# A change to a kernel

A Trainium2 kernel in raw Bass. Each change is traced through the code before it is run; then its result is given, and at the end why.

## The inputs

From the reference program:

~~~python
kernel_name = 'mk_adaln_d1_jaxref_r4_bb4f68'
~~~

The reference program's inputs, by name, type and shape:

~~~text
L0_attn_x: float32 [8, 2048, 256]
L0_attn_Wq: float32 [256, 1024]
L0_attn_Wk: float32 [256, 1024]
L0_attn_Wv: float32 [256, 1024]
L0_attn_Wo: float32 [1024, 256]
L0_attn_Wa: float32 [256, 16]
L0_attn_ba: float32 [16]
L0_ffn_gate_W: float32 [256, 8]
L0_ffn_gate_b: float32 [8]
L0_ffn_expert_W: float32 [8, 256, 256]
L0_ffn_expert_b: float32 [8, 256]
L0_c: float32 [8, 256]
L0_wmod: float32 [256, 1536]
~~~

## The kernel

This version passes the check below. Parts that the changes do not touch are left out, as marked.

~~~python
import concourse.bass as bass
from concourse import mybir
from contextlib import ExitStack
F32 = mybir.dt.float32
F32R = mybir.dt.float32r
ALU = mybir.AluOpType
ACT = mybir.ActivationFunctionType
AX_X = mybir.AxisListType.X
BATCH, SEQ, D = 8, 2048, 256
HEADS, DH = 16, 64
P_DIM = HEADS * DH
EXPERTS = 8
LN_EPS = 1e-5
DEN_EPS = 1e-6
# ... lines 15 to 19 left out
CH = 128
HALF = CH // 2
SLICE = CH // 4
NCH = 4
GT = CH * NCH
NG = BATCH * SEQ // GT
GPB = SEQ // GT
KT = D // 128
PAIRS = HEADS // 2
PT = P_DIM // 128
VW = DH + 1
LO = 32
ROWS = LO + HEADS
ROWS_A = 64
def after(eng, sem, count):
    if isinstance(count, int) and count <= 0:
        return
    eng.wait_ge(sem, count)
def exists(T):
    return not isinstance(T, int) or 0 <= T < NG
def leads(T):
    return isinstance(T, int) and T == -1
# ... lines 42 to 50 stand in the diff
def batch_row(T):
    b = T // GPB if isinstance(T, int) else T >> (GPB.bit_length() - 1)
    return b if isinstance(b, int) else b.with_bounds(min_val=0, max_val=BATCH - 1)
def attention_steps(eng, step):
    for T in (-1, 0, 1):
# ... lines 56 to 61 left out
    for T in (NG - 2, NG - 1):
# ... lines 63 to 68 left out
    for T in range(GPB):
# ... lines 70 to 73 left out
    for T in range(NG - GPB, NG):
        group(T, T % GPB)
def adaln_block(nc, x, Wq, Wk, Wv, Wo, Wa, ba, gate_W, gate_b, expert_W, expert_b, c, wmod, out):
    tokens = x.rearrange("b (g c p) d -> (b g) p c d", p=CH, c=NCH)
    out_tokens = out.rearrange("b (g c p) d -> (b g) p c d", p=CH, c=NCH)
    x1_dram = nc.dram_tensor("x1_dram", [NG, CH, NCH, D], F32, kind="Internal").ap()
    gates_dram = nc.dram_tensor("gates_dram", [2, BATCH, D], F32, kind="Internal").ap()
# ... lines 81 to 87 stand in the diff
    with ExitStack() as ctx:
        def sb(name, shape, dt=F32):
            return ctx.enter_context(nc.sbuf_tensor(name, shape, dt))
        def sem(name):
            return ctx.enter_context(nc.semaphore(name))
        w_names = ["wq", "wk", "wv"]
        w_hi = {n: sb(n + "_hi", [128, KT, P_DIM], F32R) for n in w_names}
        w_lo = {n: sb(n + "_lo", [128, KT, P_DIM], F32R) for n in w_names}
        wo_hi, wo_lo = (sb("wo_" + h, [128, PT, D], F32R) for h in ("hi", "lo"))
        wa = sb("wa", [128, KT, HEADS])
# ... lines 98 to 105 stand in the diff
        half_neg = sb("half_neg", [128, NCH])
        silu_t = sb("silu_t", [128, KT, BATCH])
        x_in = sb("x_in", [128, NCH, D])
# ... lines 109 to 115 left out
        h_hi = [sb(f"h_hi{i}", [128, KT, GT], F32R) for i in range(2)]
        h_lo = [sb(f"h_lo{i}", [128, KT, GT], F32R) for i in range(2)]
        v_sb = sb("v_sb", [128, NCH, HEADS, VW])
# ... lines 119 to 148 stand in the diff
        silu_e = sem("silu_e"); silu_step = sem("silu_step"); silu_ps = sem("silu_ps"); siluT_ready = sem("siluT_ready")
        mod_ps = sem("mod_ps"); mod_ready = sem("mod_ready"); gates_step = sem("gates_step")
        gates_stored = sem("gates_stored"); ga_loaded = sem("ga_loaded"); ba_ready = sem("ba_ready")
        x_loaded = sem("x_loaded"); res_loaded = sem("res_loaded"); x1_stored = sem("x1_stored")
        ln_step = sem("ln_step"); var_ready = sem("var_ready"); rstd_ready = sem("rstd_ready"); xn_ready = sem("xn_ready")
        hT_ps = sem("hT_ps"); h32_ready = sem("h32_ready"); h_hi_ready = sem("h_hi_ready"); h_lo_ready = sem("h_lo_ready")
        z_ps = sem("z_ps"); zb_ready = sem("zb_ready"); z_exp = sem("z_exp"); a_step = sem("a_step"); a_split = sem("a_split"); a_ready = sem("a_ready")
        arow_ps = sem("arow_ps"); az_ready = sem("az_ready")
        lam_step = sem("lam_step"); lam_hi_ready = sem("lam_hi_ready"); lam_ready = sem("lam_ready")
        v_ps = sem("v_ps"); v_ready = sem("v_ready")
        wo_ps = sem("wo_ps"); wo_scaled = sem("wo_scaled"); x1_ready = sem("x1_ready")
        stats_seen = sem("stats_seen")
        q_ps = sem("q_ps"); q_exp = sem("q_exp"); q_neg = sem("q_neg"); q_pos = sem("q_pos"); q_ready = sem("q_ready")
        k_ps = sem("k_ps"); k_exp = sem("k_exp"); k_neg = sem("k_neg"); k_pos = sem("k_pos"); k_ready = sem("k_ready")
        abc_ps = sem("abc_ps"); decay_ready = sem("decay_ready")
        lam_ps = sem("lam_ps"); qs_ready = sem("qs_ready"); lam_end_ready = sem("lam_end_ready")
        s_ps = sem("s_ps"); p_ready = sem("p_ready")
        ktr_ps = sem("ktr_ps"); kd_ready = sem("kd_ready")
        u_ps = sem("u_ps"); state_step = sem("state_step"); entry_clamped = sem("entry_clamped")
        num_ps = sem("num_ps"); den_step = sem("den_step"); o_ready = sem("o_ready")
        oT_ps = sem("oT_ps"); oT_hi_ready = sem("oT_hi_ready"); oT_lo_ready = sem("oT_lo_ready")
# ... lines 170 to 177 stand in the diff
                 (Wk, w_hi["wk"], w_lo["wk"], p_flat[:, 0:W]),
                 (Wo[0:P_DIM // 2], wo_hi[:, 0:PT // 2, :], wo_lo[:, 0:PT // 2, :], wide(x_res[:, :, :], "c d")),
                 (Wo[P_DIM // 2:], wo_hi[:, PT // 2:, :], wo_lo[:, PT // 2:, :], wide(qs_sb[:, :, :], "a n"))]
# ... lines 181 to 186 left out
        def _(sp):
            wm = wmod.rearrange("(k p) n -> p k n", p=128)
            sp.dma_start(c_sb, c).then_inc(small_loaded, 16)
            sp.dma_start(ba2[:, :], ba.partition_broadcast(128)).then_inc(small_loaded, 16)
# ... lines 191 to 197 stand in the diff
                rows = src.rearrange("(k p) n -> p k n", p=128)
                sp.dma_start(raw.rearrange("p (k n) -> p k n", n=src.shape[1]), rows).then_inc(w_loaded[n], 16)
            sp.wait_ge(gates_step, 4)
            sp.dma_start(gates_dram.rearrange("s b d -> b s d"), gates).then_inc(gates_stored, 16)
            sp.wait_ge(gates_stored, 16)
            sp.dma_start(ga[:, :, :], gates_dram[0].partition_broadcast(128)).then_inc(ga_loaded, 16)
            def step(T, s, u):
# ... lines 205 to 208 left out
                if u == 0 and exists(T):
                    if isinstance(T, int) and T == 0:
                        sp.wait_ge(lo_split, WO0 + 1)
# ... lines 212 to 221 left out
        def _(pool):
# ... lines 223 to 252 left out
            def lam_low(T):
                pool.wait_ge(lam_hi_ready, T + 1)
                hi, lo = (lam[at:at + HEADS, :, :].rearrange("r c i -> r (c i)") for at in (0, LO))
                pool.tensor_tensor(lo, lam_row[:, :], hi.bitcast(F32), ALU.subtract).then_inc(lam_ready, 1)
            def add_residual(T, j):
                if j == 0:
                    pool.wait_ge(res_loaded, (T + 1) * 16)
                pool.wait_ge(wo_scaled, T * 2 + j + 1)
                rows = x_res[:, 2 * j:2 * j + 2, :]
                pool.tensor_tensor(rows, rows, xn[:, 2 * j:2 * j + 2, :], ALU.add).then_inc(x1_ready, 1)
# ... lines 263 to 290 stand in the diff
            act.wait_ge(small_loaded, 16 * SMALL)
            act.activation(c_e, c_sb, ACT.Exp, scale=-1.0).then_inc(silu_e, 1)
            def split_weight(n):
                _, hi, _, raw = big_w[n]
                act.wait_ge(w_loaded[n], 16)
                act.activation(wide(hi[:, :, :], "k n"), raw, ACT.Copy).then_inc(hi_split, 1)
            def v_out(T, half, ch):
                act.wait_ge(v_ps, T * 8 + half * NCH + ch + 1)
                hs = half * (HEADS // 2)
                act.activation(v_sb[:, ch, hs:hs + HEADS // 2, 0:DH],
                               DENSE[:, :].rearrange("p (h d) -> p h d", d=DH), ACT.Copy).then_inc(v_ready, 1)
            def h_out(T, s, kt):
# ... lines 303 to 306 left out
                act.activation(h32[:, kt, :], DENSE[:, :], ACT.Identity, bias=mod[:, 0, kt, bass.ds(b, 1)],
                               scale=mod[:, 1, kt, bass.ds(b, 1)]).then_inc(h32_ready, 1)
                act.wait_ge(h32_ready, T * 2 + kt + 1)
                act.activation(h_hi[s][:, kt, :], h32[:, kt, :], ACT.Copy).then_inc(h_hi_ready, 1)
            def dense_out(T, s, u, part):
                job, of, so, k = dense_at(T, s, u, part)
                if job == "v":
                    v_out(of, k // NCH, k % NCH)
                if job == "h":
                    h_out(of, so, k)
# ... lines 317 to 354 stand in the diff
                dense_out(T, s, u, 1)
                if leads(T):
                    for n in SPLIT_AT.get(u, ()):
                        split_weight(n)
                if exists(T):
                    n = T * PAIRS + u
                    act.wait_ge(oT_ps, n + 1)
                    act.activation(oT_hi[:, u, :], K[:, :], ACT.Copy).then_inc(oT_hi_ready, 1)
# ... lines 363 to 369 left out
        def _(pe):
            pe.wait_ge(consts_ready, 8)
            pe.wait_ge(silu_step, 3)
            for kt in range(KT):
                mm = pe.transpose(DENSE[:, kt * BATCH:(kt + 1) * BATCH], c_e[:, kt * 128:(kt + 1) * 128],
# ... lines 375 to 392 stand in the diff
            def three_pass(dst, pairs):
                last = len(pairs) - 1
                for n, (s_hi, s_lo, m_hi, m_lo) in enumerate(pairs):
                    pe.matmul(dst, s_hi, m_hi, start=(n == 0), stop=False)
                    pe.matmul(dst, s_hi, m_lo, start=False, stop=False)
                    mm = pe.matmul(dst, s_lo, m_hi, start=False, stop=(n == last))
                return mm
            def project(Tn, sn, p, w, dst, done):
                h, l = h_hi[sn], h_lo[sn]
                cols = slice(p * 128, (p + 1) * 128)
# ... lines 403 to 410 stand in the diff
                for ch in range(NCH):
                    mm = pe.transpose(DENSE[:, ch * CH:(ch + 1) * CH], xn[:, ch, kt * 128:(kt + 1) * 128], ident[:, :])
# ... lines 413 to 418 stand in the diff
                            mm = pe.matmul(DENSE[at:at + SLICE, ch * HEADS:(ch + 1) * HEADS],
                                           h32[:, kt, ch * CH + at:ch * CH + at + SLICE], wa[:, kt, :],
                                           start=(kt == 0), stop=(kt == KT - 1))
# ... lines 422 to 428 stand in the diff
                mm.then_inc(arow_ps, 1)
# ... lines 430 to 445 stand in the diff
                    pe.wait_ge(lo_split, WV + 1)
                pe.wait_ge(h_lo_ready, T * 2 + 2)
                tok = slice(ch * CH, (ch + 1) * CH)
                cols = slice(half * 512, (half + 1) * 512)
                three_pass(DENSE[:, :], [(h_hi[s][:, kt, tok], h_lo[s][:, kt, tok], w_hi["wv"][:, kt, cols],
# ... lines 451 to 457 stand in the diff
                else:
                    pe.wait_ge(wo_scaled, T * 2 + 1)
                for i in range(2):
                    tok = slice((2 * j + i) * CH, (2 * j + i + 1) * CH)
                    mm = three_pass(DENSE[:, i * D:(i + 1) * D],
                                    [(oT_hi[:, pt, tok], oT_lo[:, pt, tok], wo_hi[:, pt, :], wo_lo[:, pt, :])
                                     for pt in range(PT)])
                mm.then_inc(wo_ps, 1)
            def dense_job(T, s, u, part):
                job, of, so, k = dense_at(T, s, u, part)
                if job == "wo":
                    wo_job(of, k)
                if job == "v":
                    v_job(of, so, k // NCH, k % NCH)
                if job == "h":
                    h_job(of, k)
                if job == "z":
                    z_job(of)
                if job == "a":
                    arow_job(of)
            def step(T, s, u):
                n = T * PAIRS + u
# ... lines 480 to 572 stand in the diff
            dve.wait_ge(silu_e, 1)
            dve.tensor_scalar(c_e, c_e, 1.0, None, ALU.add).then_inc(silu_step, 1)
            dve.wait_ge(silu_step, 1)
            dve.reciprocal(c_e, c_e).then_inc(silu_step, 1)
            dve.wait_ge(silu_step, 2)
            dve.tensor_tensor(c_e, c_e, c_sb, ALU.mult).then_inc(silu_step, 1)
            dve.tensor_scalar(ba2[:, :], ba2[:, :], DECAY_BIAS_SHIFT, None, ALU.add).then_inc(ba_ready, 1)
            dve.wait_ge(silu_ps, 1)
# ... lines 581 to 588 stand in the diff
                dve.wait_ge(hi_split, n + 1)
                dve.tensor_tensor(wide(lo[:, :, :], "k n"), raw, wide(hi[:, :, :], "k n").bitcast(F32), ALU.subtract)\
                   .then_inc(lo_split, 1)
            def wo_out(T, s, j):
# ... lines 593 to 598 left out
                dve.tensor_tensor(xn[:, 2 * j:2 * j + 2, :], DENSE[:, :].rearrange("p (c d) -> p c d", d=D), gb,
                                  ALU.mult).then_inc(wo_scaled, 1)
# ... lines 601 to 623 left out
            def sigmoid_step(T, k):
                a, hi, lo = (a_cols[:, :, at:at + HEADS] for at in (ROWS_A, 0, LO))
                if k == 0:
                    dve.wait_ge(z_exp, T + 1)
                    dve.tensor_scalar(a_tok[:, :, :], a_tok[:, :, :], 1.0, None, ALU.add).then_inc(a_step, 1)
                if k == 1:
                    after(dve, arow_ps, T)
                    dve.wait_ge(a_step, T * 3 + 1)
                    dve.reciprocal(a.bitcast(F32), a_tok[:, :, :]).then_inc(a_step, 1)
                if k == 2:
                    dve.wait_ge(a_step, T * 3 + 2)
                    dve.tensor_copy(hi, a.bitcast(F32)).then_inc(a_step, 1)
                if k == 3:
                    dve.wait_ge(a_step, T * 3 + 3)
                    dve.tensor_tensor(lo, a.bitcast(F32), hi.bitcast(F32), ALU.subtract).then_inc(a_split, 1)
                if k == 4:
                    dve.wait_ge(a_split, T + 1)
                    dve.memset(a_cols[0:1, :, 0:ROWS].bitcast(F32), 0.0).then_inc(a_ready, 1)
            def decay_products(T):
                dve.wait_ge(arow_ps, T + 1)
                after(dve, lam_ready, T)
                for ch in range(NCH):
                    tok = slice(ch * CH, (ch + 1) * CH)
                    dve.tensor_tensor_scan(lam_row[:, tok], DENSE[ROWS_A:ROWS_A + HEADS, tok], zero_row[:, :], 1.0,
                                           ALU.mult, ALU.add).then_inc(lam_step, 1)
            def dense_out(T, s, u, part):
                job, of, so, k = dense_at(T, s, u, part)
                if job == "wo":
                    wo_out(of, so, k)
                if job == "z":
# ... lines 654 to 724 stand in the diff
                                    Q[:, :].rearrange("p (c i) -> p c i", i=CH)[:, :, CH - 1:CH]).then_inc(lam_end_ready, 1)
# ... lines 726 to 736 stand in the diff
                if exists(T):
# ... lines 738 to 743 stand in the diff
            mods = SA[:, 0:MOD_A * KT * BATCH].rearrange("p (m k b) -> p m k b", k=KT, b=BATCH)
            for m in range(MOD_A):
                dve.tensor_scalar(mod[:, m, :, :], mods[:, m, :, :], float(m % 2), None, ALU.add)\
                   .then_inc(mod_ready, 1)
            g_ps = SB[0:BATCH, :].rearrange("b (s d) -> b s d", s=2)
            dve.tensor_scalar(gates_sign, g_ps, 0.0, 2.0, ALU.is_ge, ALU.mult).then_inc(gates_step, 1)
            dve.tensor_scalar(gates, g_ps, -1.0, None, ALU.mult).then_inc(gates_step, 1)
# ... lines 751 to 753 left out
            dve.scalar_tensor_tensor(gates, gates_sign, -1.0, gates, ALU.add, ALU.mult).then_inc(gates_step, 1)
            attention_steps(dve, step)
def expert_phase(nc, x1_dram, gates_dram, gate_W, gate_b, expert_W, expert_b, out_tokens, mod, ident, bank):
    EW = EXPERTS * D
    EB = 512 // D
    BLOCKS = 2 * EXPERTS // EB
    EB_ROWS = 2 * LO + EXPERTS
    BLOCK_ADDS = 2 * EB
    with ExitStack() as ctx:
        def sb(name, shape, dt=F32):
            return ctx.enter_context(nc.sbuf_tensor(name, shape, dt))
        def sem(name):
            return ctx.enter_context(nc.semaphore(name))
# ... lines 767 to 785 left out
        red = sb("red", [128, 8, NCH])
        comb = [sb(f"comb{i}", [128, NCH, EXPERTS]) for i in range(2)]
        comb_cols = sb("comb_cols", [128, NCH, EB_ROWS], F32R)
# ... lines 789 to 795 stand in the diff
        out_stored = [sem(f"out_stored{i}") for i in range(GPB)]
        ln_step = sem("ln2_step"); var_ready = sem("var2_ready"); rstd_ready = sem("rstd2_ready"); xn_ready = sem("xn2_ready")
        hT_ps = sem("h2T_ps"); h32_ready = sem("h2_32_ready"); h_hi_ready = sem("h2_hi_ready"); h_lo_ready = sem("h2_lo_ready")
# ... lines 799 to 811 left out
        def _(sp):
# ... lines 813 to 841 left out
        def _(pool):
# ... lines 843 to 847 left out
            def result(T, s, pair):
# ... lines 849 to 854 left out
                rows = x1[s][:, 2 * pair:2 * pair + 2, :]
# ... lines 856 to 868 left out
        def _(act):
            def group(T, s):
# ... lines 871 to 882 left out
                for kt in range(KT):
                    act.wait_ge(hT_ps, Tn * 2 + kt + 1)
                    act.activation(h32[:, kt, :], HT[:, :], ACT.Identity, bias=mod[:, 2, kt, bass.ds(b, 1)],
                                   scale=mod[:, 3, kt, bass.ds(b, 1)]).then_inc(h32_ready, 1)
# ... lines 887 to 1124 left out
~~~

## The check

Each version is built for the chip and then run in the instruction-level simulator with its race detector on. The run must end, and the outputs must be finite and agree with the reference within bounds. A version can fail by a data race, a semaphore race, a deadlock, NaN or inf, wrong values, a read of memory that it has not written, or a refusal by the build. The simulator fills memory that was never written with NaN and refuses most reads of bytes that still belong to an earlier tile.

## Change 1, to the kernel above

~~~diff
--- before.py
+++ after.py
@@ -42,9 +42,9 @@
 def unit(T, u, ahead):
     Tn, p = (T, u + ahead) if u + ahead < PAIRS else (T + 1, u + ahead - PAIRS)
     return Tn, p, Tn * PAIRS + p
-DENSE_JOBS = {(0, 0): ("wo", -1, 0), (0, 1): ("wo", -1, 1), (1, 0): ("v", 0, 4), (1, 1): ("v", 0, 5),
-              (2, 0): ("v", 0, 6), (2, 1): ("h", 1, 0), (3, 0): ("v", 0, 7), (3, 1): ("h", 1, 1), (4, 0): ("z", 1, 0),
-              (4, 1): ("v", 1, 0), (5, 0): ("a", 1, 0), (5, 1): ("v", 1, 1), (6, 0): ("v", 1, 2), (7, 0): ("v", 1, 3)}
+DENSE_JOBS = {(0, 0): ("wo", -1, 0), (0, 1): ("wo", -1, 1), (1, 1): ("v", 0, 6), (2, 0): ("v", 0, 7), (2, 1): ("h", 1, 0),
+              (3, 0): ("h", 1, 1), (3, 1): ("v", 1, 0), (4, 0): ("z", 1, 0), (4, 1): ("v", 1, 1), (5, 0): ("a", 1, 0),
+              (5, 1): ("v", 1, 2), (6, 1): ("v", 1, 3), (7, 0): ("v", 1, 4), (7, 1): ("v", 1, 5)}
 def dense_at(T, s, u, part):
     job, ahead, k = DENSE_JOBS.get((u, part), (None, 0, 0))
     return (job, T + ahead, s if ahead == 0 else 1 - s, k) if exists(T + ahead) else (None, T, s, k)
@@ -81,7 +81,9 @@
     with ExitStack() as keep:
         mod = keep.enter_context(nc.sbuf_tensor("mod", [128, 4, KT, BATCH], F32))
         ident = keep.enter_context(nc.sbuf_tensor("ident", [128, 128], F32))
-        bank = [keep.enter_context(nc.psum_tensor(f"bank{i}", [128, 512], F32)) for i in range(8)]
+        bank = [keep.enter_context(nc.psum_tensor(f"bank{i}", [128, 512], F32)) for i in range(5)]
+        pair = keep.enter_context(nc.psum_tensor("bank_pair", [128, 2, 512], F32))
+        bank += [pair, keep.enter_context(nc.psum_tensor("bank7", [128, 512], F32))]
         attention_phase(nc, tokens, Wq, Wk, Wv, Wo, Wa, ba, c, wmod, x1_dram, gates_dram, mod, ident, bank)
         expert_phase(nc, x1_dram, gates_dram, gate_W, gate_b, expert_W, expert_b, out_tokens, mod, ident, bank)
 def attention_phase(nc, tokens, Wq, Wk, Wv, Wo, Wa, ba, c, wmod, x1_dram, gates_dram, mod, ident, bank):
@@ -98,8 +100,8 @@
         ba2 = sb("ba2", [128, HEADS])
         ga = sb("ga", [128, BATCH, D])
         eye4 = sb("eye4", [128, NCH, CH])
-        head_sel = sb("head_sel", [ROWS, HEADS, DH], F32R)
-        head_sel32 = sb("head_sel32", [ROWS, HEADS])
+        head_sel = sb("head_sel", [128, HEADS, DH], F32R)
+        head_sel32 = sb("head_sel32", [128, HEADS])
         zero_row = sb("zero_row", [HEADS, CH])
         bound = sb("bound", [128, NG // 2])
         neg_bound = sb("neg_bound", [128, NG // 2])
@@ -119,30 +121,30 @@
         a_tok = sb("a_tok", [128, NCH, HEADS])
         a_cols = sb("a_cols", [128, NCH, ROWS_A + HEADS], F32R)
         lam_row = sb("lam_row", [HEADS, GT])
-        az = [sb(f"az{i}", [ROWS, NCH, CH], F32R) for i in range(2)]
-        lam = sb("lam", [ROWS, NCH, CH], F32R)
+        az = [sb(f"az{i}", [128, NCH, CH], F32R) for i in range(2)]
+        lam = sb("lam", [128, NCH, CH], F32R)
         oT_hi = sb("oT_hi", [128, PT, GT], F32R)
         oT_lo = sb("oT_lo", [128, PT, GT], F32R)
-        q_sb = sb("q_sb", [128, GT])
-        k_sb = sb("k_sb", [128, GT])
-        positive = sb("positive", [128, GT])
+        qk_sb = sb("qk_sb", [128, 2, GT])
+        q_sb, k_sb = qk_sb[:, 0, :], qk_sb[:, 1, :]
+        q_plus = sb("q_plus", [128, GT])
+        k_plus = sb("k_plus", [128, GT])
         qs_sb = sb("qs_sb", [128, 2, GT])
         lam_end = sb("lam_end", [128, 2, NCH])
         decay = sb("decay", [128, 2, GT])
         p_sb = sb("p_sb", [128, 2, 2, GT])
         kd_sb = sb("kd_sb", [128, NCH, 128])
-        s_mid = sb("s_mid", [128, 2, NCH - 1, 2 * VW])
-        carry = sb("carry", [128, 2, PAIRS, 2 * VW])
+        s_mid = sb("s_mid", [128, 2, NCH - 1, VW])
+        carry = sb("carry", [128, 2, PAIRS, VW])
         den = sb("den", [128, 2, NCH])
         rden = sb("rden", [128, 2, NCH])
         o_sb = sb("o_sb", [128, NCH, 128])
         c_sb, c_e = h32[0:BATCH, 0, 0:D], h32[0:BATCH, 0, D:2 * D]
         gates = kd_sb[0:BATCH, :, :].rearrange("b c n -> b (c n)").rearrange("b (s d) -> b s d", s=2)
         gates_sign = o_sb[0:BATCH, :, :].rearrange("b c n -> b (c n)").rearrange("b (s d) -> b s d", s=2)
-        Q, K, SA, SB, KTR, NUM0, NUM1, DENSE = bank
+        Q, K, SA, SB, KTR, NUM, DENSE = bank
         S = [SA, SB]
-        U = [KTR[:, ch * 2 * VW:(ch + 1) * 2 * VW] for ch in range(NCH - 1)] + [NUM0[:, 0:2 * VW]]
-        NUM = [NUM0, NUM1]
+        U = [KTR[:, ch * VW:(ch + 1) * VW] for ch in range(NCH)]
         wmod_loaded = sem("wmod_loaded"); small_loaded = sem("small_loaded"); w_loaded = [sem(f"w_loaded{i}") for i in range(5)]
         hi_split = sem("hi_split"); lo_split = sem("lo_split")
         consts_ready = sem("consts_ready"); carry_ready = sem("carry_ready"); ones_ready = sem("ones_ready"); fills = sem("fills")
@@ -170,8 +172,8 @@
         def wide(t, dims):
             return t.rearrange(f"p {dims} -> p ({dims})")
         p_flat, v_flat = wide(p_sb[:, :, :, :], "a h n"), wide(v_sb[:, :, :, :], "c h v")
-        carry_flat = wide(carry[:, :, :, :], "a h v")
-        wmod_half = [t[:, 0:KT * 3 * D].rearrange("p (k n) -> p k n", k=KT) for t in (p_flat, carry_flat)]
+        wmod_part = [[t[:, 0:3 * D] for t in (p_flat, p_flat[:, 3 * D:])],
+                     [wide(t[:, :, :], "a n")[:, 0:3 * D] for t in (decay, qk_sb)]]
         W, WO = KT * P_DIM, PT // 2 * D
         WQ, WV, WK, WO0, WO1 = range(5)
         big_w = [(Wq, w_hi["wq"], w_lo["wq"], v_flat[:, 0:W]), (Wv, w_hi["wv"], w_lo["wv"], v_flat[:, W:2 * W]),
@@ -191,7 +193,8 @@
             sp.dma_start(wa[:, :, :], Wa.rearrange("(k p) n -> p k n", p=128)).then_inc(small_loaded, 16)
             sp.dma_start(x_in[:, :, :], tokens[0]).then_inc(x_loaded, 16)
             for half in range(2):
-                sp.dma_start(wmod_half[half], wm[:, :, half * 3 * D:(half + 1) * 3 * D]).then_inc(wmod_loaded, 16)
+                for kt in range(KT):
+                    sp.dma_start(wmod_part[half][kt], wm[:, kt, half * 3 * D:(half + 1) * 3 * D]).then_inc(wmod_loaded, 16)
             for n, (src, _, _, raw) in enumerate(big_w):
                 if n == WK:
                     sp.wait_ge(mod_ps, 1)
@@ -263,28 +266,23 @@
             def step(T, s, u):
                 Ta, _, a = unit(T, u, 2)
                 if exists(Ta):
-                    pool.wait_ge(q_exp, a + 1)
-                    pool.tensor_tensor(q_sb[:, :], positive[:, :], q_sb[:, :], ALU.add).then_inc(q_ready, 1)
+                    pool.wait_ge(k_exp, a + 1)
+                    pool.tensor_tensor(k_sb, k_plus[:, :], k_sb, ALU.add).then_inc(k_ready, 1)
                 if u == 0 and exists(T + 1) and not leads(T):
                     reciprocal_deviation(T + 1)
+                if exists(Ta):
+                    pool.wait_ge(q_exp, a + 1)
+                    pool.tensor_tensor(q_sb, q_plus[:, :], q_sb, ALU.add).then_inc(q_ready, 1)
                 if u == 0 and exists(T - 1):
                     add_residual(T - 1, 0)
-                if exists(Ta):
-                    pool.wait_ge(k_exp, a + 1)
-                    pool.tensor_tensor(k_sb[:, :], positive[:, :], k_sb[:, :], ALU.add).then_inc(k_ready, 1)
-                if u == 0 and exists(T - 1):
                     add_residual(T - 1, 1)
                 if u in (2, 3) and exists(T + 1):
                     h_low(T + 1, 1 - s, u - 2)
                 if leads(T) and u == 4:
                     pool.wait_ge(lo_split, WV + 1)
                     pool.memset(v_sb[:, :, :, DH:VW], 1.0).then_inc(ones_ready, 1)
-                    pool.wait_ge(ones_ready, 1)
                 if u == 5 and exists(T + 1):
-                    if exists(Ta):
-                        pool.wait_ge(k_ready, a + 1)
                     lam_low(T + 1)
-                    pool.wait_ge(lam_ready, T + 2)
             attention_steps(pool, step)
         @block.scalar
         def _(act):
@@ -317,38 +315,33 @@
                 if job == "a":
                     act.wait_ge(arow_ps, of + 1)
                     after(act, abc_ps, ((of - 1) * PAIRS + PAIRS - 1) * 2)
-                    act.activation(az[so][:, :, :].rearrange("r c i -> r (c i)"), DENSE[0:ROWS, :], ACT.Copy)\
+                    act.activation(az[so][0:ROWS, :, :].rearrange("r c i -> r (c i)"), DENSE[0:ROWS, :], ACT.Copy)\
                        .then_inc(az_ready, 1)
+            def elu_parts(a, x, t, plus, x_ps, x_neg, x_pos, x_exp):
+                act.wait_ge(x_ps, a + 1)
+                act.activation(t, x[:, :], ACT.Relu, scale=-1.0).then_inc(x_neg, 1)
+                act.activation(plus[:, :], x[:, :], ACT.Relu).then_inc(x_pos, 1)
+                act.wait_ge(x_neg, a + 1)
+                act.activation(t, t, ACT.Exp, scale=-1.0).then_inc(x_exp, 1)
             def step(T, s, u):
-                Tb, _, b = unit(T, u, 1)
                 Ta, _, a = unit(T, u, 2)
-                if exists(Tb):
-                    if isinstance(Tb, int) and b == 0:
+                if exists(Ta):
+                    after(act, k_ready, a)
+                    elu_parts(a, K, k_sb, k_plus, k_ps, k_neg, k_pos, k_exp)
+                    after(act, qs_ready, a)
+                    elu_parts(a, Q, q_sb, q_plus, q_ps, q_neg, q_pos, q_exp)
+                dense_out(T, s, u, 0)
+                if exists(Ta):
+                    if isinstance(Ta, int) and a == 0:
                         act.wait_ge(gates_stored, 16)
-                    act.wait_ge(decay_ready, 2 * b + 2)
-                    act.wait_ge(ktr_ps, b + 1)
+                    act.wait_ge(decay_ready, 2 * a + 2)
+                    act.wait_ge(ktr_ps, a + 1)
                     for ch in range(NCH):
                         for hd in range(2):
                             ins = act.activation(kd_sb[:, ch, hd * DH:(hd + 1) * DH],
                                                  KTR[:, ch * CH + hd * DH:ch * CH + (hd + 1) * DH], ACT.Copy,
                                                  scale=decay[:, hd, (ch + 1) * CH - 1:(ch + 1) * CH])
                     ins.then_inc(kd_ready, 1)
-                if exists(Ta):
-                    act.wait_ge(q_ps, a + 1)
-                    after(act, qs_ready, a)
-                    act.activation(q_sb[:, :], Q[:, :], ACT.Relu, scale=-1.0).then_inc(q_neg, 1)
-                    after(act, k_ready, a)
-                    act.activation(positive[:, :], Q[:, :], ACT.Relu).then_inc(q_pos, 1)
-                    act.wait_ge(q_neg, a + 1)
-                    act.activation(q_sb[:, :], q_sb[:, :], ACT.Exp, scale=-1.0).then_inc(q_exp, 1)
-                dense_out(T, s, u, 0)
-                if exists(Ta):
-                    act.wait_ge(k_ps, a + 1)
-                    act.activation(k_sb[:, :], K[:, :], ACT.Relu, scale=-1.0).then_inc(k_neg, 1)
-                    act.wait_ge(q_ready, a + 1)
-                    act.activation(positive[:, :], K[:, :], ACT.Relu).then_inc(k_pos, 1)
-                    act.wait_ge(k_neg, a + 1)
-                    act.activation(k_sb[:, :], k_sb[:, :], ACT.Exp, scale=-1.0).then_inc(k_exp, 1)
                 if u == 4 and exists(T + 1):
                     act.wait_ge(zb_ready, T + 2)
                     act.activation(a_tok[:, :, :], a_tok[:, :, :], ACT.Exp, scale=-1.0).then_inc(z_exp, 1)
@@ -375,18 +368,18 @@
                                   ident[0:BATCH, 0:BATCH])
             mm.then_inc(silu_ps, 1)
             pe.wait_ge(siluT_ready, 1)
-            pe.wait_ge(wmod_loaded, 32)
+            pe.wait_ge(wmod_loaded, 16 * 2 * KT)
             for m, sec in enumerate(SECTION):
                 for kt in range(KT):
                     col = (m * KT + kt) * BATCH
-                    w = wmod_half[sec // 3][:, :, (sec % 3) * D + kt * 128:(sec % 3) * D + (kt + 1) * 128]
+                    cols = slice((sec % 3) * D + kt * 128, (sec % 3) * D + (kt + 1) * 128)
                     for k2 in range(KT):
-                        pe.matmul(SA[:, col:col + BATCH], w[:, k2, :], silu_t[:, k2, :],
+                        pe.matmul(SA[:, col:col + BATCH], wmod_part[sec // 3][k2][:, cols], silu_t[:, k2, :],
                                   start=(k2 == 0), stop=(k2 == KT - 1))
             for g in range(2):
                 for k2 in range(KT):
                     mm = pe.matmul(SB[0:BATCH, g * D:(g + 1) * D], silu_t[:, k2, :],
-                                   wmod_half[g][:, k2, 2 * D:3 * D], start=(k2 == 0), stop=(k2 == KT - 1))
+                                   wmod_part[g][k2][:, 2 * D:3 * D], start=(k2 == 0), stop=(k2 == KT - 1))
             mm.then_inc(mod_ps, 1)
             pe.wait_ge(mod_ready, 3)
             pe.wait_ge(gates_step, 3)
@@ -403,8 +396,8 @@
                 three_pass(dst[:, :], [(w_hi[w][:, kt, cols], w_lo[w][:, kt, cols], h[:, kt, :], l[:, kt, :])
                                        for kt in range(KT)]).then_inc(done, 1)
             def h_job(T, kt):
-                after(pe, v_ready, (T - 1) * 8 + 7 + kt)
                 if kt == 0:
+                    after(pe, v_ready, T * 8)
                     pe.wait_ge(xn_ready, T + 1)
                 else:
                     pe.wait_ge(h32_ready, T * 2 + 1)
@@ -413,6 +406,7 @@
                 mm.then_inc(hT_ps, 1)
             def z_job(T):
                 pe.wait_ge(h32_ready, T * 2 + 2)
+                pe.wait_ge(v_ready, T * 8 + 1)
                 for ch in range(NCH):
                     for kt in range(KT):
                         for at in range(0, CH, SLICE):
@@ -422,7 +416,7 @@
                 mm.then_inc(z_ps, 1)
             def arow_job(T):
                 pe.wait_ge(a_ready, T + 1)
-                pe.wait_ge(v_ready, T * 8 + 1)
+                pe.wait_ge(v_ready, T * 8 + 2)
                 for ch in range(NCH):
                     mm = pe.transpose(DENSE[0:ROWS_A + HEADS, ch * CH:(ch + 1) * CH], a_cols[:, ch, :].bitcast(F32),
                                       ident[:, :])
@@ -430,16 +424,15 @@
             def v_job(T, s, half, ch):
                 n = T * 8 + half * NCH + ch
                 if half == 0 and ch == 0:
+                    pe.wait_ge(h32_ready, T * 2 + 2)
+                elif half == 0 and ch == 1:
                     pe.wait_ge(zb_ready, T + 1)
-                    after(pe, num_ps, ((T - 1) * PAIRS + PAIRS // 2) * 2)
-                elif half == 1 and ch == 0:
-                    after(pe, wo_scaled, T * 2)
-                    after(pe, v_ready, n)
-                elif half == 0 and ch == 1:
+                elif half == 0 and ch == 2:
                     pe.wait_ge(az_ready, T + 1)
                     pe.wait_ge(lam_step, (T + 1) * NCH)
-                elif half == 1 and ch == NCH - 1 and exists(T + 1):
-                    pe.wait_ge(h32_ready, (T + 1) * 2 + 1)
+                elif half == 1 and ch == 2:
+                    after(pe, wo_scaled, T * 2)
+                    pe.wait_ge(v_ready, n)
                 else:
                     pe.wait_ge(v_ready, n)
                 if isinstance(T, int) and T == 0 and n == 0:
@@ -451,7 +444,7 @@
                                           w_lo["wv"][:, kt, cols]) for kt in range(KT)]).then_inc(v_ps, 1)
             def wo_job(T, j):
                 if j == 0:
-                    after(pe, v_ready, T * 8 + (12 if exists(T + 1) else 8))
+                    after(pe, v_ready, T * 8 + (14 if exists(T + 1) else 8))
                     pe.wait_ge(oT_lo_ready, T * PAIRS + PAIRS)
                     if isinstance(T, int) and T == 0:
                         pe.wait_ge(lo_split, WO1 + 1)
@@ -480,93 +473,84 @@
                 Tb, pb, b = unit(T, u, 1)
                 Ta, pa, a = unit(T, u, 2)
                 sa = s if u + 2 < PAIRS else 1 - s
-                if exists(Tb):
-                    pe.wait_ge(q_ready, b + 1)
-                    pe.wait_ge(k_ready, b + 1)
-                    pe.wait_ge(decay_ready, 2 * b + 2)
-                    for ch in range(NCH):
-                        tok = slice(ch * CH, (ch + 1) * CH)
-                        for hd in range(2):
-                            rows = slice(hd * DH, (hd + 1) * DH)
-                            mm = pe.matmul(S[hd][:, tok], k_sb[rows, tok], q_sb[rows, tok], start=True, stop=True)
-                            if ch == NCH - 1:
-                                mm.then_inc(s_ps, 1)
-                    after(pe, state_step, b * 8 - 2)
-                    for ch in range(NCH):
-                        mm = pe.transpose(KTR[:, ch * CH:(ch + 1) * CH], k_sb[:, ch * CH:(ch + 1) * CH], ident[:, :])
-                    mm.then_inc(ktr_ps, 1)
+                sb_ = s if u + 1 < PAIRS else 1 - s
+                head_rows = [slice(hd * DH, (hd + 1) * DH) for hd in range(2)]
+                halves = [slice(half * HALF, (half + 1) * HALF) for half in range(2)]
                 if exists(Ta):
                     pe.wait_ge(h_lo_ready, Ta * 2 + 2)
                     if isinstance(Ta, int) and a == 0:
                         pe.wait_ge(lo_split, WK + 1)
+                    after(pe, oT_lo_ready, a - 2)
+                    project(Ta, sa, pa, "wk", K, k_ps)
                     after(pe, qs_ready, a)
                     project(Ta, sa, pa, "wq", Q, q_ps)
-                dense_job(T, s, u, 0)
-                if exists(Ta):
                     pe.wait_ge(az_ready, Ta + 1)
                     after(pe, p_ready, 2 * a)
                     for hd in range(2):
                         hcol = head_sel[:, 2 * pa + hd, 0:1]
-                        pe.matmul(S[hd][:, :], hcol.to_broadcast([ROWS, 128]),
+                        pe.matmul(S[hd][:, :], hcol.to_broadcast([128, 128]),
                                   az[sa][:, :, :].rearrange("r c i -> r (c i)"),
                                   start=True, stop=True).then_inc(abc_ps, 1)
-                    after(pe, oT_lo_ready, a - 2)
-                    project(Ta, sa, pa, "wk", K, k_ps)
-                if exists(T):
-                    pe.wait_ge(qs_ready, n + 1)
-                    pe.wait_ge(p_ready, 2 * n + 2)
-                    pe.wait_ge(state_step, n * 8 + 8)
-                    after(pe, o_ready, 2 * n)
-                    for ch in range(NCH):
-                        tok = slice(ch * CH, (ch + 1) * CH)
-                        state = carry[:, s, u, :] if ch == 0 else s_mid[:, u % 2, ch - 1, :]
-                        at = (ch % 2) * 2 * VW
-                        pe.matmul(NUM[ch // 2][:, at:at + 2 * VW], qs_sb[:, u % 2, tok], state, start=(ch % 2 == 0), stop=False)
-                    for ch in range(NCH):
-                        for hd in range(2):
-                            at = ((ch % 2) * 2 + hd) * VW
-                            for half in range(2):
-                                rows = slice(half * HALF, (half + 1) * HALF)
-                                keys = slice(0, (half + 1) * HALF)
-                                mm = pe.matmul(NUM[ch // 2][rows, at:at + VW],
-                                               p_sb[keys, u % 2, hd, ch * CH + half * HALF:ch * CH + (half + 1) * HALF],
-                                               v_sb[keys, ch, 2 * u + hd, :], start=False,
-                                               stop=(ch % 2 == 1 and hd == 1))
-                        if ch % 2:
-                            mm.then_inc(num_ps, 1)
+                dense_job(T, s, u, 0)
                 if exists(Ta):
                     pe.wait_ge(lam_ready, Ta + 1)
                     pe.wait_ge(q_pos, a + 1)
                     pe.matmul(Q[:, :], head_sel[:, 2 * pa:2 * pa + 2, :].rearrange("r h d -> r (h d)"),
                               lam[:, :, :].rearrange("r c i -> r (c i)"), start=True, stop=True).then_inc(lam_ps, 1)
-                def states(chunks):
-                    for ch in chunks:
-                        for hd in range(2):
-                            rows = slice(hd * DH, (hd + 1) * DH)
-                            mm = pe.matmul(U[ch][rows, hd * VW:(hd + 1) * VW], kd_sb[:, ch, rows],
-                                           v_sb[:, ch, 2 * pb + hd, :], start=True, stop=True)
-                    mm.then_inc(u_ps, 1)
-                if exists(Tb):
-                    pe.wait_ge(kd_ready, b + 1)
-                    if isinstance(Tb, int) and b == 0:
-                        pe.wait_ge(ones_ready, 1)
-                    pe.wait_ge(v_ready, Tb * 8 + (NCH if pb < PAIRS // 2 else 2 * NCH))
-                    states(range(NCH - 1))
+                    pe.wait_ge(k_ready, a + 1)
+                    after(pe, state_step, a * NCH)
+                    for ch in range(NCH):
+                        mm = pe.transpose(KTR[:, ch * CH:(ch + 1) * CH], k_sb[:, ch * CH:(ch + 1) * CH], ident[:, :])
+                    mm.then_inc(ktr_ps, 1)
                 dense_job(T, s, u, 1)
-                def transpose_o(half):
-                    pe.wait_ge(o_ready, 2 * n + half + 1)
-                    for ch in (2 * half, 2 * half + 1):
-                        mm = pe.transpose(K[:, ch * CH:(ch + 1) * CH], o_sb[:, ch, :], ident[:, :])
-                    return mm
                 if exists(T):
                     if exists(Ta):
                         pe.wait_ge(k_pos, a + 1)
-                    transpose_o(0)
+                    pe.wait_ge(o_ready, n + 1)
+                    for ch in range(NCH):
+                        mm = pe.transpose(K[:, ch * CH:(ch + 1) * CH], o_sb[:, ch, :], ident[:, :])
+                    mm.then_inc(oT_ps, 1)
+                if exists(Ta):
+                    pe.wait_ge(q_ready, a + 1)
+                    pe.wait_ge(decay_ready, 2 * a + 2)
+                    for ch in range(NCH):
+                        tok = slice(ch * CH, (ch + 1) * CH)
+                        for half in range(2):
+                            keys = slice(ch * CH + half * HALF, ch * CH + (half + 1) * HALF)
+                            for hd in range(2):
+                                rows = head_rows[hd]
+                                mm = pe.matmul(S[hd][halves[half], tok], k_sb[rows, keys], q_sb[rows, tok], start=True, stop=True)
+                    mm.then_inc(s_ps, 1)
                 if exists(Tb):
-                    after(pe, o_ready, 2 * b - 1)
-                    states(range(NCH - 1, NCH))
-                if exists(T):
-                    transpose_o(1).then_inc(oT_ps, 1)
+                    pe.wait_ge(qs_ready, b + 1)
+                    pe.wait_ge(state_step, b * NCH + NCH - 1)
+                    after(pe, o_ready, b)
+                    for ch in range(NCH):
+                        state = carry[:, sb_, pb, :] if ch == 0 else s_mid[:, pb % 2, ch - 1, :]
+                        for half in range(2):
+                            query = slice(ch * CH + half * HALF, ch * CH + (half + 1) * HALF)
+                            for hd in range(2):
+                                rows = head_rows[hd]
+                                pe.matmul(NUM[halves[half], hd, ch * VW:(ch + 1) * VW], qs_sb[rows, pb % 2, query], state[rows, :],
+                                          start=(ch == 0), stop=False)
+                    pe.wait_ge(p_ready, 2 * b + 2)
+                    for ch in range(NCH):
+                        for hd in range(2):
+                            for half in range(2):
+                                query = slice(ch * CH + half * HALF, ch * CH + (half + 1) * HALF)
+                                mm = pe.matmul(NUM[halves[half], hd, ch * VW:(ch + 1) * VW], p_sb[:, pb % 2, hd, query],
+                                               v_sb[:, ch, 2 * pb + hd, :], start=False, stop=(ch == NCH - 1))
+                    mm.then_inc(num_ps, 1)
+                if exists(Ta):
+                    pe.wait_ge(kd_ready, a + 1)
+                    if isinstance(Ta, int) and a == 0:
+                        pe.wait_ge(ones_ready, 1)
+                    pe.wait_ge(v_ready, Ta * 8 + (NCH if pa < PAIRS // 2 else 2 * NCH))
+                    for ch in range(NCH):
+                        for hd in range(2):
+                            rows = head_rows[hd]
+                            mm = pe.matmul(U[ch][rows, :], kd_sb[:, ch, rows], v_sb[:, ch, 2 * pa + hd, :], start=True, stop=True)
+                    mm.then_inc(u_ps, 1)
             attention_steps(pe, step)
         @block.vector
         def _(dve):
@@ -581,8 +565,8 @@
             dve.tensor_copy(silu_t[:, :, :], DENSE[:, 0:KT * BATCH].rearrange("p (k b) -> p k b", b=BATCH))\
                .then_inc(siluT_ready, 1)
             dve.wait_ge(consts_ready, 8)
-            dve.tensor_copy(head_sel[:, :, :], head_sel32[:, :].unsqueeze(2).to_broadcast([ROWS, HEADS, DH]))
-            for t in (lam, a_cols):
+            dve.tensor_copy(head_sel[:, :, :], head_sel32[:, :].unsqueeze(2).to_broadcast([128, HEADS, DH]))
+            for t in (lam, az[0], az[1], a_cols):
                 dve.memset(t[:, :, :].bitcast(F32), 0.0)
             def split_weight(n):
                 _, hi, lo, raw = big_w[n]
@@ -654,71 +638,42 @@
                     z_out(of)
                 if job == "a":
                     decay_products(of)
-            def chain(Tb, sb_, pb, b, ch, hd):
-                entry = carry[:, sb_, pb, :]
-                nb = pb % 2
-                if ch == 0 and hd == 0:
-                    if sb_ == 0 and not (isinstance(Tb, int) and Tb == 0):
-                        i = Tb >> 1
-                        dve.wait_ge(state_step, (b - PAIRS + 1) * 8)
+            def chain(Ta, sa, pa, a, ch):
+                entry = carry[:, sa, pa, :]
+                na = pa % 2
+                if ch == 0:
+                    if sa == 0 and not (isinstance(Ta, int) and Ta == 0):
+                        i = Ta >> 1
+                        dve.wait_ge(state_step, (a - PAIRS + 1) * NCH)
                         dve.tensor_scalar(entry, entry, bound[:, bass.ds(i, 1)], neg_bound[:, bass.ds(i, 1)],
                                           ALU.min, ALU.max).then_inc(entry_clamped, 1)
-                        dve.wait_ge(entry_clamped, Tb * (PAIRS // 2) - PAIRS + pb + 1)
-                    if isinstance(Tb, int) and b == 0:
+                        dve.wait_ge(entry_clamped, Ta * (PAIRS // 2) - PAIRS + pa + 1)
+                    if isinstance(Ta, int) and a == 0:
                         dve.wait_ge(carry_ready, 1)
-                    dve.wait_ge(lam_end_ready, b + 1)
-                    dve.wait_ge(u_ps, 2 * b + 1)
-                if ch == NCH - 1 and hd == 0:
-                    dve.wait_ge(u_ps, 2 * b + 2)
-                src = entry if ch == 0 else s_mid[:, nb, ch - 1, :]
-                dst = s_mid[:, nb, ch, :] if ch < NCH - 1 else carry[:, 1 - sb_, pb, :]
-                rows = slice(hd * DH, (hd + 1) * DH)
-                cols = slice(hd * VW, (hd + 1) * VW)
+                    dve.wait_ge(lam_end_ready, a + 1)
+                    dve.wait_ge(u_ps, a + 1)
+                src = entry if ch == 0 else s_mid[:, na, ch - 1, :]
+                dst = s_mid[:, na, ch, :] if ch < NCH - 1 else carry[:, 1 - sa, pa, :]
                 if ch:
-                    dve.wait_ge(state_step, b * 8 + ch * 2 + hd - 1)
-                dve.scalar_tensor_tensor(dst[rows, cols], src[rows, cols], lam_end[rows, nb, ch:ch + 1], U[ch][rows, cols],
-                                         ALU.mult, ALU.add).then_inc(state_step, 1)
+                    dve.wait_ge(state_step, a * NCH + ch)
+                dve.scalar_tensor_tensor(dst, src, lam_end[:, na, ch:ch + 1], U[ch], ALU.mult, ALU.add).then_inc(state_step, 1)
             def step(T, s, u):
                 n = T * PAIRS + u
                 Tb, pb, b = unit(T, u, 1)
                 Ta, pa, a = unit(T, u, 2)
-                nb = (u + 1) % 2
                 na = u % 2
-                sb_ = s if u + 1 < PAIRS else 1 - s
-                if exists(Tb):
-                    for hd in range(2):
-                        dve.wait_ge(s_ps, 2 * b + hd + 1)
-                        dve.wait_ge(decay_ready, 2 * b + hd + 1)
-                        dve.tensor_tensor(p_sb[:, nb, hd, :], S[hd][:, :], decay[:, hd, :], ALU.mult)\
-                           .then_inc(p_ready, 1)
+                sa = s if u + 2 < PAIRS else 1 - s
                 if u == 2 and exists(T + 1) and not leads(T):
                     ln_apply(T + 1)
                 if u == 0 and exists(T + 1) and not leads(T):
                     ln_stats(T + 1)
-                dense_out(T, s, u, 0)
                 if exists(Ta):
                     after(dve, kd_ready, a)
                     for hd in range(2):
                         dve.wait_ge(abc_ps, 2 * a + hd + 1)
                         dve.tensor_tensor_scan(decay[:, hd, :], S[hd][:, :], eye4[:, :, :].rearrange("p c i -> p (c i)"),
                                                0.0, ALU.mult, ALU.add).then_inc(decay_ready, 1)
-                if exists(T):
-                    for half in range(2):
-                        dve.wait_ge(num_ps, 2 * n + half + 1)
-                        num = NUM[half][:, 0:4 * VW].rearrange("p (e v) -> p e v", v=VW)
-                        dve.tensor_scalar(den[:, half, :].unsqueeze(2), num[:, :, DH:VW], DEN_EPS, None, ALU.add)\
-                           .then_inc(den_step, 1)
-                        dve.wait_ge(den_step, 4 * n + 2 * half + 1)
-                        dve.reciprocal(rden[:, half, :], den[:, half, :]).then_inc(den_step, 1)
-                        dve.wait_ge(den_step, 4 * n + 2 * half + 2)
-                        dve.tensor_tensor(o_sb[:, 2 * half:2 * half + 2, :].rearrange("p c (h d) -> p (c h) d", d=DH),
-                                          num[:, :, 0:DH], rden[:, half, :].unsqueeze(2).to_broadcast([128, 4, DH]),
-                                          ALU.mult).then_inc(o_ready, 1)
-                for k in range((NCH - 1) * 2):
-                    if exists(Tb):
-                        chain(Tb, sb_, pb, b, k // 2, k % 2)
-                    if u == 4 and exists(T + 1):
-                        sigmoid_step(T + 1, k)
+                dense_out(T, s, u, 0)
                 if exists(Ta):
                     dve.wait_ge(lam_ps, a + 1)
                     dve.tensor_copy(lam_end[:, na, :].unsqueeze(2),
@@ -726,11 +681,8 @@
                     dve.wait_ge(q_ready, a + 1)
                     if isinstance(Ta, int) and a == 0:
                         dve.wait_ge(lo_split, WO1 + 1)
-                    dve.tensor_tensor(qs_sb[:, na, :], Q[:, :], q_sb[:, :], ALU.mult).then_inc(qs_ready, 1)
+                    dve.tensor_tensor(qs_sb[:, na, :], Q[:, :], q_sb, ALU.mult).then_inc(qs_ready, 1)
                 dense_out(T, s, u, 1)
-                if exists(Tb):
-                    for hd in range(2):
-                        chain(Tb, sb_, pb, b, NCH - 1, hd)
                 if leads(T):
                     for k in SPLIT_AT.get(u, ()):
                         split_weight(k)
@@ -738,6 +690,28 @@
                     dve.wait_ge(oT_hi_ready, n + 1)
                     dve.tensor_tensor(oT_lo[:, u, :], K[:, :], oT_hi[:, u, :].bitcast(F32), ALU.subtract)\
                        .then_inc(oT_lo_ready, 1)
+                if exists(Ta):
+                    dve.wait_ge(s_ps, a + 1)
+                    for hd in range(2):
+                        dve.wait_ge(decay_ready, 2 * a + hd + 1)
+                        dve.tensor_tensor(p_sb[:, na, hd, :], S[hd][:, :], decay[:, hd, :], ALU.mult)\
+                           .then_inc(p_ready, 1)
+                if exists(Tb):
+                    dve.wait_ge(num_ps, b + 1)
+                    num = NUM[:, :, 0:NCH * VW].rearrange("p h (c v) -> p h c v", v=VW)
+                    after(dve, oT_ps, b)
+                    dve.tensor_scalar(den[:, :, :].unsqueeze(3), num[:, :, :, DH:VW], DEN_EPS, None, ALU.add)\
+                       .then_inc(den_step, 1)
+                    dve.wait_ge(den_step, 2 * b + 1)
+                    dve.reciprocal(rden[:, :, :], den[:, :, :]).then_inc(den_step, 1)
+                    dve.wait_ge(den_step, 2 * b + 2)
+                    dve.tensor_tensor(o_sb[:, :, :].rearrange("p c (h d) -> p h c d", d=DH), num[:, :, :, 0:DH],
+                                      rden[:, :, :].unsqueeze(3).to_broadcast([128, 2, NCH, DH]), ALU.mult).then_inc(o_ready, 1)
+                for k in range(NCH + 1):
+                    if exists(Ta) and k < NCH:
+                        chain(Ta, sa, pa, a, k)
+                    if u == 4 and exists(T + 1):
+                        sigmoid_step(T + 1, k)
             ln_stats(0)
             ln_apply(0)
             dve.wait_ge(mod_ps, 1)
@@ -789,7 +763,7 @@
         combT = sb("combT", [EB_ROWS, GT], F32R)
         acc = [sb(f"acc{i}", [128, NCH, D]) for i in range(2)]
         Y = bank[0:4]
-        HT, GATE, BIAS = bank[4], bank[5], bank[6:8]
+        HT, GATE, BIAS = bank[4], bank[5][:, 0, :], [bank[5][:, 1, :], bank[6]]
         loaded = sem("e_loaded"); eb_loaded = sem("eb_loaded"); ew_loaded = [sem(f"ew_loaded{i}") for i in range(EXPERTS // EB)]; gb_loaded = sem("gb_loaded"); hi_split = sem("e_hi_split"); lo_split = sem("e_lo_split")
         fills = sem("e_fills")
         x1_loaded = [sem(f"x1_loaded{i}") for i in range(GPB)]
~~~

### Trace

1. Hunks in order.
- `DENSE_JOBS`: new slots for v and h jobs on DENSE.
- `bank`: five banks, two-bank `bank_pair`, `bank7`.
- `head_sel`, `head_sel32`, `az`, `lam`: ROWS=48 to 128 partitions.
- `qk_sb`, `q_plus`, `k_plus`; `s_mid`, `carry` halved; `NUM` is the pair; `U` all in KTR.
- `wmod_part` staged in `p_sb`, `decay`, `qk_sb`; four DMAs, wait 64.
- Pool step: k add before q add; three waits removed.
- ACT: `elu_parts`; kd moved to unit a.
- PE: job waits, reordered step, 64-row tiled S and NUM matmuls.
- DVE: `az` memset, one `chain` op per chunk, tail moved.
- Expert phase: bank mapping.

2. Space and shapes. Per partition: `carry` falls 8320 to 4160, `s_mid` 3120 to 1560, q/k buffers rise 6144 to 8192. Net drop of 3672 bytes. PSUM: 5+2+1=8. `NUM` uses 260 columns per bank, `U` 260 of KTR. `wmod_part`: `p_flat` 0:768 and 768:1536; `decay` and `qk_sb` hold 1024 each. All fit. Expert GATE and BIAS keep separate physical banks.

3. `head_sel32` rows 48..127. DVE now reads them: `head_sel32[:, :].unsqueeze(2).to_broadcast([128, HEADS, DH])`. The writer lies in the left-out pool lines 223 to 252, unchanged by the diff. Whether it covers `[:, :]` or 48 rows is not printed. The printed uses of this tensor are whole-tensor slices. `az` and `lam` rows 48..127 are zeroed by the memset loop, so finite selector values contribute zero there.

4. The `az` memset against the ACT write `az[so][0:ROWS...]`. ACT waits `arow_ps`; `arow_job` waits `a_ready`, raised by DVE at `sigmoid_step` k=4, after several of its own `a_step` waits. The same chain covers the `a_cols` memset and, through `az_ready`, the PE read.

5. DENSE order for group T: wo(T-1,0), wo(T-1,1), v6, v7, h(T+1,0), h(T+1,1), v0', z, v1', a, v2', v3', v4', v5'. Wait for each previous reader, T=1:
- wo(0,0): `v_ready` 14, last v is (1,5), count 14. For of=NG-1: T*8+8, last v7. Matches.
- v6: `wo_scaled` T*2=2, both wo outs.
- v7: `v_ready` 15. h(2,0): 16. h(2,1): `h32_ready` 5.
- v0': `h32_ready` 6. z: `v_ready` 17. v1': `zb_ready` 3. a: `v_ready` 18.
- v2': `az_ready`, `lam_step` 12. v3' to v5': `v_ready` n.
At T=-1 h(0,0) waits for 0 and follows the prologue. Every link holds.

6. `v_sb` overwrite by ACT after NUM reads. NUM now runs for unit b one step early. Heads 0..7 of T are last read by NUM of pair 3, step u=2; v0' is at u=3 part 1, later on PE, and `v_out` waits `v_ps`, so the removed `num_ps` wait is covered by the `v_ps` increment of a later matmul; the Trainium skill page "TensorE: Matmul & The Clock Gate" states matmuls complete in program order. Heads 8..15: pair 7 at u=6; v4' at u=7. Reads: pa=0 of T+1 at u=6 needs v3' (6,1), issued earlier in that step; pa=4 at u=2 needs v7 (2,0). Both met.

7. q/k buffers. ACT rewrites `k_sb` after `k_ready` a and `k_ps` a+1; that projection follows the S matmuls and transposes of a-1 on PE. `k_plus`: after `k_ready` a. `q_sb`, `q_plus`: `qs_ready` a, which DVE raised after `q_ready` a. Pool reads `plus` on `x_exp`, raised by a later ACT instruction than the Relu write; the passing code has that shape, and ACT waits `x_neg` between, in a strict FIFO queue. First write of `qk_sb` over wmod: `k_ps` 1 follows the mod matmuls. `decay`: `abc_ps` likewise.

8. PSUM banks, step u.
- K: projection waits `oT_lo_ready` a-2 = n, the previous step's transposes drained. `o` transposes wait `k_pos`. Exp touches SBUF only.
- Q: projection waits `qs_ready` a; lam matmul waits `q_pos`.
- S: abc waits `p_ready` 2a; S matmuls wait `decay_ready` 2a+2. Each element is written once with start=True; clearing bits leaves data. hd 0 and 1 are different row tiles in different banks.
- KTR: transposes wait `state_step` 4a, all chains of a-1; U waits `kd_ready` a+1; one write per element.
- NUM: waits `o_ready` b. DVE `o_sb` write waits `oT_ps` b = n+1.

9. NUM accumulation. `start=(ch == 0)` fires once per bank (hd) and per half (quadrants 0-1 or 2-3). The page "PSUM — Partial Sum Buffer" says the clear covers the bank times written quadrants; ch 1..3 find bits clear and overwrite, then p·v accumulates. Row-tile question: state matmuls of hd 1 use rows 64..127 into bank 1 only, hd 0 rows 0..63 into bank 0 only. The full-row p·v matmuls follow after `pe.wait_ge(p_ready, 2 * b + 2)`; that wait does not drain PE, so a 128-row matmul into bank 0 follows a 64-row hd 1 write into bank 1, and reaches bank 1 two instructions later. These are different tiling modes using overlapping rows; the collision described concerns row tiles of one mode. Values: p is now read over all 128 keys, which needs `decay` zero below the diagonal: scan starts at 0 and `eye4` adds 1 at column p; column 0 of each chunk is zeroed by `a_cols[0:1...]` memset. Zero times finite is zero.

10. State semantics. Rows 0..63 hold hd 0, 64..127 hd 1 in one VW block; `U[ch][rows, :]` and `lam_end` rows agree. NUM b reads `carry[sb_, pb]`, `s_mid` 0..2: `state_step` 4b+3 covers chain ch 2 of b, hence the clamp. Overwrite of `s_mid[na]` by a=b+1... parity differs; the same parity was read by NUM a-2, before `u_ps` a+1. `carry[1-sa, pa]` was read eight units earlier. The `carry` fill behind `carry_ready` is left out; no staging aliases it now.

11. `decay` WAR. The scan for a waits `kd_ready` a; DVE's own p read of a-1 completed, since `abc_ps` 2a+1 follows PE's `p_ready` 2a wait. `p_sb[na]`: read by NUM a-2, before `s_ps` a+1; first write over the Wk staging follows `lo_split` WK+1. `qs_sb[na]`: `lam_ps` a+1 follows NUM a-2. `den`, `rden`: `num_ps` b+1 follows `o_ready` b.

12. Deadlock, step T=-1, u=4 to 6. `sigmoid_step` at DVE's end of u=4 needs `z_exp`, from ACT after kd a; kd needs scan and `ktr_ps`, both earlier. v1' (4,1) needs `zb_ready`, DVE part 0 after the scan. Step u=5 abc uses `az` of Ta=T; at u=6 Ta=T+1, `az_ready` and `lam_ready` from u=5. v2' needs `az_ready`, ACT part 0, before kd. ACT kd precedes part 1 out; `ktr_ps` precedes part 1 job. u=0: pool `reciprocal_deviation` needs `ln_stats`, first on DVE; `add_residual` follows q add, and `qs` on DVE precedes wo out 1. u=2,3: `h_low` late, `h_lo_ready` needed by v0' at (3,1): pool reaches it after `q_exp`, ACT `h_out` at part 1 for u=2 and part 0 for u=3. `ones_ready` at u=4 waits the WV split, v0' at (-1,3,1) waits `lo_split` WV+1; `SPLIT_AT` is left out, so whether that split comes before u=3 is not shown. If it sits at u≥3, ACT's `v_out` blocks ahead of it.

13. Removed pool self-waits: `lam_low` consumers wait `lam_ready`; the next pool ops touch other buffers.

14. Weighing. No printed line yields a fault. Open points are the timing of `SPLIT_AT` against the earlier v0 job and the `head_sel32` fill. The riskiest new access is KTR reuse for `U`, closed by `after(pe, state_step, a * NCH)` and `kd_ready`. The forecast is a pass.

Verdict before the run: it passes the check (chance of passing: 62 in 100).

### Result

The version failed with a data race.

~~~text
RaceCondition: Serialization hazard (Pool instruction with Q7 core 2 writing SBUF partitions 32-47 then Pool instruction with Q7 core 0 writing SBUF partitions 32-47): the earlier instruction is Pool instruction #24 and engine Pool is only synchronized with Pool instructions through #23 when the current instruction issues; two Q7 cores both reading, or both writing, the same 16 SBUF partitions at the same time can corrupt data and hang the Pool engine (seen on trn2 hardware). Make the Pool engine wait for the earlier instruction's completion before it issues the current one.
Earlier instruction:
I-185 :  PL Memset wait:S[lo_split]>=2 out=[dt.float32@v_sb_set+64:[[4160, 128], [65, 64]]] mode=Const constant=1065353216  update:S[ones_ready]++1
Current instruction:
I-187 :  PL TensorTensor wait:S[lam_hi_ready]>=1 out=[dt.float32r@lam_set+16384:[[512, 16], [1, 512]]] in=[dt.float32@lam_row_set:[[512, 16], [1, 512]], dt.float32@lam_set:[[512, 16], [1, 512]]] op=AluOpType.subtract  update:S[lam_ready]++1
~~~

## Trying a fix

The earlier instruction, Pool #24, is the `ones_ready` memset of `v_sb`: 128 partitions, so Q7 core 2 writes partitions 32-47. The current one is `lam_low(0)`: `lo` starts at partition `LO` = 32, so core 0 writes 32-47. Its wait on `lam_hi_ready` proves Pool only through #23. The change removed `pool.wait_ge(ones_ready, 1)`, taking Pool order for core order. Two more places slip alike: at u=5 of later groups the q addition spans 128 partitions before `lam_low`, and the k addition of u=6 follows it without a wait for `lam_ready`. A repair must wait on both sides of each `lam_low`. Before it, the old `k_ready` wait alone no longer suffices, because the q addition now comes last; `q_ready` is needed too.

~~~diff
--- before.py
+++ after.py
@@ -282,6 +282,11 @@
                     pool.wait_ge(lo_split, WV + 1)
                     pool.memset(v_sb[:, :, :, DH:VW], 1.0).then_inc(ones_ready, 1)
+                    pool.wait_ge(ones_ready, 1)
                 if u == 5 and exists(T + 1):
+                    if exists(Ta):
+                        pool.wait_ge(k_ready, a + 1)
+                        pool.wait_ge(q_ready, a + 1)
                     lam_low(T + 1)
+                    pool.wait_ge(lam_ready, T + 2)
             attention_steps(pool, step)
         @block.scalar
~~~

Every 128-partition Pool instruction beside `lam_low` is now complete before the core mapping changes, in the lead-in and in later groups. The counts fit: `lam_low(T + 1)` raises `lam_ready` to T+2, and both additions for unit a are issued before their waits. Each wait names Pool's own earlier work, so no cycle arises. The remaining risk is a second fault hidden behind this one, likely in the reordered PE and DVE work or in the left-out `head_sel32` fill. Chance of passing: 77 in 100.

The patched version passed the check.

The pass confirms that the restored order clears the reported pair and that no second fault shows in the simulator; the patched version was not run on a chip. It cures the fault and gives up only the overlap of `lam_low` with its Pool neighbours. The waits around the later `lam_low` were not tested alone, and the message names only the lead-in pair. That the q addition before a later `lam_low` can still be running there rests partly on the writer of `lam_hi_ready`, which stands in left-out lines. `k_ready` adds no order that `q_ready` lacks. "Every 128-partition Pool instruction beside `lam_low` is now complete" fits those before it; those after it wait.

## Why change 1 failed

The deciding rule comes from the message: two Q7 cores may not both write, or both read, the same 16 partitions at once, even in different tensors. The Trainium skill page "GPSIMD Engine Reference" states that consecutive Pool instructions are no barrier between cores. Before the change, three Pool waits on Pool's own work fenced `lam_low`. On trn2 such an overlap has been seen to corrupt data and hang the engine; whether these two meet depends on timing, and the failing version was not run on a chip.

The trace in hindsight. Step 13 went wrong: "Removed pool self-waits: `lam_low` consumers wait `lam_ready`; the next pool ops touch other buffers." It assumed that different buffers make Pool neighbours safe, and never asked why the passing kernel waited on Pool's own semaphores around `lam_low`. Running `step` for T=-1 at u=4 and u=5 puts the memset directly before it. Step 12 visited both for deadlock only.

Step 14's "No printed line yields a fault" is therefore false. Its open points, `SPLIT_AT` timing and the `head_sel32` fill, were not reported in either run, and the patched version passed without touching them. In step 7, "ACT waits `x_neg` between" does not cover the `plus` write: `x_neg` is raised by the Relu before it, so that closure rests on queue order alone. The byte counts of step 2 and semaphore counts of step 5 recount correctly.

To carry over. When a change removes or reorders Pool self-waits, count the Q7 cores of each Pool operand from that operand's start partition, and list the Pool instructions around it on every trip, lead-in trips included. Where different cores would both write, or both read, the same 16 partitions, in any tensor, the earlier instruction must be known complete before the later one issues, by a wait on its own semaphore or on one that follows from it, or by an explicit drain. The same holds where a core reads what a different core wrote. Where the same core serves those partitions in both instructions, this rule asks for no wait.
